# A change to a kernel

A Trainium2 kernel in Tile for eight cores. Each change is traced through the code before it is run; then its result is given, and at the end why.

## The inputs

From the reference program:

~~~python
kernel_name = 'mk_macaron_d1_jaxref_r8_d86179'
~~~

The reference program's inputs, by name, type and shape, before any split over the cores:

~~~text
L0_attn_x: bfloat16 [2, 1024, 128]
L0_attn_W_kv_down: bfloat16 [128, 128]
L0_attn_W_k_up: bfloat16 [128, 128]
L0_attn_W_v_up: bfloat16 [128, 128]
L0_attn_W_q: bfloat16 [128, 128]
L0_attn_W_q_rope: bfloat16 [128, 32]
L0_attn_W_k_rope: bfloat16 [128, 32]
L0_attn_W_o: bfloat16 [128, 128]
L0_ffn_gate_weight: bfloat16 [32, 128]
L0_ffn_gate_up_proj: bfloat16 [32, 192, 128]
L0_ffn_down_proj: bfloat16 [32, 128, 96]
~~~

## The kernel

This version passes the check below. Parts that the changes do not touch are left out, as marked.

~~~python
import numpy as np
import ml_dtypes
import concourse.bass as bass
from concourse import mybir
BF = mybir.dt.bfloat16
F = mybir.dt.float32
I32 = mybir.dt.int32
H = mybir.dt.float16
ACT = mybir.ActivationFunctionType
OP = mybir.AluOpType
AX = mybir.AxisListType
GROUPS = [list(range(8))]
P = 128
SCALE = 1.0 / float(np.sqrt(40.0))
BIG = -30000.0
SAFE = 60.0
# ... lines 17 to 20 left out
def _tables():
# ... lines 22 to 24 left out
    pcf = np.zeros((8, P, 264), np.float32)
    pcb = np.zeros((8, P, P), np.float32)
    il = np.arange(16)
# ... lines 28 to 55 left out
def ln(nc, wk, x, xn, epst, mhalf):
    st = wk.tile([P, 6], F, name="ln_st")
# ... lines 58 to 64 left out
def load(tc, s, ins, cp):
    nc = tc.nc
    pcf_h, pcb_h, cb_h = [nc.inline_tensor(a, name=n) for a, n in zip(_tables(), ("t_pcf", "t_pcb", "t_cb"))]
    s.xb = cp.tile([P, 2, P], BF, name="xb")
    s.cb = cp.tile([P, 276], BF, name="cb")
    s.pcf = cp.tile([P, 264], F, name="pcf")
# ... lines 71 to 76 left out
    s.wq = cp.tile([P, P], BF, name="wq")
    s.wqr = cp.tile([P, 32], BF, name="wqr")
    s.wop = cp.tile([P, 4, P], BF, name="wop")
    gu = ins["L0_ffn_gate_up_proj"]
    for g, eng in enumerate((nc.scalar, nc.sync)):
        eng.dma_start(out=s.wg[:, g, :, :], in_=gu[:, g * 96:(g + 1) * 96, :].rearrange("e (kj s) d -> e kj s d", s=3))
    pid = nc.sync.partition_id()
    nc.sync.dma_start(out=s.xb[:], in_=ins["L0_attn_x"].rearrange("b (i c) d -> i b c d", c=8)[:, :, bass.ds(pid, 1), :])
    s.warm = cp.tile([P, 1], F, name="warm")
# ... lines 86 to 108 left out
    s.idb = s.idt[:]
    s.onesb = s.one[:]
    s.ub = s.cb[:, 0:128]
# ... lines 112 to 114 left out
def load_late(tc, ins, s):
    wo = ins["L0_attn_W_o"].rearrange("(g h r) d -> h r g d", h=4, r=8)
    for h in range(4):
        tc.nc.sync.dma_start(out=s.wop[h * 32:h * 32 + 8, :, :], in_=wo[h])
def bcast(tc, dst, src, pat, view=None, stream=None):
    with tc.collective(replica_groups=GROUPS, shared_outs=[dst], sems=1, stream=stream) as cc:
        (recv,) = cc.sems
        n = cc.remote_dma_broadcast_einops(dst if view is None else view, src, remote_sem=recv, repeat=pat)
        cc.wait_inc(recv, n, acquire=[dst])
def route_local(nc, s, wk, ps, xnt32, mask, em, rec):
    pl = ps.tile([P, 32], F, tag="misc", name="pl")
# ... lines 126 to 129 left out
    sm = wk.tile([P, 1], F, name="sm")
# ... lines 131 to 145 left out
def route_global(nc, s, wk, ps, mall, b, em, wexp):
    pp = ps.tile([P, 32], F, tag="misc", name="pp")
    seq = [(s.lm[:, r, :], mall(r, b)) for r in range(8)]
    if b:
        seq += [(s.onesb, mall(r, 0)) for r in range(8)]
    for k, (a, m) in enumerate(seq):
        nc.tensor.matmul(pp[:], lhsT=a, rhs=m, start=(k == 0), stop=(k == len(seq) - 1))
    wkx = wk.tile([P, 32, 4], H, name="wkx")
    nc.vector.scalar_tensor_tensor(out=wkx[:], in0=pp[:, :, None].to_broadcast([P, 32, 4]), scalar=127.5, in1=em[:, :, None].to_broadcast([P, 32, 4]), op0=OP.is_lt, op1=OP.mult)
    pe = ps.tile([P, P], F, tag="misc", name="pe")
    nc.tensor.matmul(pe[:], lhsT=wkx[:].rearrange("p e k -> p (e k)"), rhs=s.idb, start=True, stop=True)
    nc.scalar.copy(out=wexp, in_=pe[:])
def chunk_w(s, gu, j):
    return s.wt[:].rearrange("p r f -> p (r f)")[:, bass.ds(gu * 24 + j, P, step=48)]
def general(tc, s, outs):
    nc = tc.nc
    with tc.sbuf_pool(name="g_c", bufs=1) as gp, tc.sbuf_pool(name="g_w", bufs=2) as wk, tc.psum_pool(name="g_ps", bufs=2) as ps:
        xt = gp.tile([P, 2, P], F, name="g_x")
        nc.vector.tensor_copy(out=xt[:], in_=s.xb[:])
        def lnt(b, xnt, xnt32=None):
            xn = wk.tile([P, P], F, name="g_xn")
            ln(nc, wk, xt[:, b, :], xn[:], None, s.mhalf[:])
            pt = ps.tile([P, P], F, tag="misc", name="g_pt")
# ... lines 169 to 172 left out
        def moe():
            mask = gp.tile([P, 2, 32], BF, name="g_mask")
            mall = gp.tile([P, 8, 2, 32], BF, name="g_mall")
            em = gp.tile([P, 2, 32], F, name="g_em")
            rec = gp.tile([P, 2], F, name="g_rec")
# ... lines 178 to 183 left out
            for b in range(2):
                wexp = wk.tile([P, P], H, name="g_wexp")
                route_global(nc, s, wk, ps, lambda r, bb: mall[:, r, bb, :], b, em[:, b, :], wexp[:])
                hw = wk.tile([P, 24, P], BF, name="g_hw")
                for j in range(24):
                    pgu = ps.tile([P, 2, P], F, tag="misc", name="g_pgu")
# ... lines 190 to 195 left out
                    nc.vector.tensor_mul(hw[:, j, :], h[:], wexp[:])
                po = ps.tile([P, P], F, tag="misc", name="g_po")
                for j in range(24):
                    nc.tensor.matmul(po[:], lhsT=hw[:, j, :], rhs=chunk_d(s, j), start=(j == 0), stop=(j == 23))
                nc.vector.scalar_tensor_tensor(out=xt[:, b, :], in0=po[:], scalar=rec[:, b:b + 1], in1=xt[:, b, :], op0=OP.mult, op1=OP.add)
        def attn():
# ... lines 202 to 204 left out
            nc.vector.reduce_sum(out=cv[:], in_=s.pcf[:, 256:264], axis=AX.X)
            nc.vector.tensor_scalar(out=iv[:], in0=iv[:], scalar1=cv[:], scalar2=-3.0e37, op0=OP.is_gt, op1=OP.mult)
            kl = gp.tile([P, 2, 2, P], H, name="g_kl")
            ql = gp.tile([P, 2, 2, P], H, name="g_ql")
            vl = gp.tile([P, 2, P], H, name="g_vl")
            ka = gp.tile([P, 8, 2, 2, P], H, name="g_ka")
            va = gp.tile([P, 8, 2, P], H, name="g_va")
            for b in range(2):
                xnt = wk.tile([P, P], H, name="g_xa")
                lnt(b, xnt[:])
                for base, dst in ((0, kl), (3, ql)):
                    pk = ps.tile([P, 3, P], F, tag="misc", name="g_pk")
                    for a in range(3):
                        nc.tensor.matmul(pk[:, a, :], lhsT=s.wkq[:, base + a, :], rhs=xnt[:], start=(a == 0), stop=(a == 2), skip_group_check=True)
                    ms = wk.tile([P, P], F, name="g_ms")
                    nk = wk.tile([P, 2, P], F, name="g_nk")
                    nc.vector.tensor_mul(ms[:], pk[:, 2, :], s.pcf[:, 128:256])
                    nc.vector.tensor_mul(nk[:], pk[:, 0:2, :], s.pcf[:, None, 0:128].to_broadcast([P, 2, P]))
                    nc.vector.tensor_add(dst[:, b], nk[:], ms[:, None, :].to_broadcast([P, 2, P]))
                pv = ps.tile([P, P], F, tag="misc", name="g_pv")
                nc.tensor.matmul(pv[:], lhsT=xnt[:], rhs=s.wv[:], start=True, stop=True)
                nc.scalar.copy(out=vl[:, b, :], in_=pv[:])
            bcast(tc, ka[:].rearrange("p r b a t -> p r (b a t)"), kl[:].rearrange("p b a t -> p (b a t)"), "R p f -> S p R f")
            bcast(tc, va[:].rearrange("p r b t -> p r (b t)"), vl[:].rearrange("p b t -> p (b t)"), "R p f -> S p R f")
            for b in range(2):
                at = wk.tile([P, 16, 32], BF, name="g_at")
                nc.vector.memset(at[:], 0.0)
                for h in range(16):
                    g, h4 = h // 4, h % 4
                    a, r0 = g // 2, (g % 2) * 64
                    qh = wk.tile([P, P], H, name="g_qh")
                    nc.vector.tensor_mul(qh[r0:r0 + 64], ql[r0:r0 + 64, b, a, :], s.mq[r0:r0 + 64, h4:h4 + 1].to_broadcast([64, P]))
                    sc = wk.tile([P, 8, P], F, name="g_sc")
                    for c4 in range(2):
                        pq = ps.tile([P, 4, P], F, tag="misc", name="g_pq")
                        nc.tensor.matmul(pq[:], lhsT=qh[r0:r0 + 64], rhs=ka[r0:r0 + 64, c4 * 4:c4 * 4 + 4, b, a, :], start=True, stop=True)
# ... lines 241 to 250 stand in the diff
                    wt = wk.tile([P, 8, P], BF, name="g_wt")
                    nc.vector.tensor_copy(out=wt[:], in_=pw[:])
                    po = ps.tile([P, 8], F, tag="misc", name="g_pav")
                    for c in range(8):
                        nc.tensor.matmul(po[:], lhsT=wt[:, c, :], rhs=va[:, c, b, h * 8:h * 8 + 8], start=(c == 0), stop=(c == 7))
                    nc.vector.reciprocal(out=sm[:], in_=sm[:])
                    nc.vector.tensor_scalar(out=at[:, h, 0:8], in0=po[:], scalar1=sm[:], scalar2=None, op0=OP.mult)
                pa = ps.tile([P, 4, P], BF, tag="misc", name="g_pa")
                for g in range(4):
                    nc.tensor.transpose(pa[:, g, :], at[:, 4 * g:4 * g + 4, :].rearrange("p a b -> p (a b)"), s.idb)
                att = wk.tile([P, 4, P], BF, name="g_att")
                nc.vector.tensor_copy(out=att[:], in_=pa[:])
                po2 = ps.tile([P, P], F, tag="misc", name="g_po2")
                for g in range(4):
# ... lines 265 to 269 left out
        for b in range(2):
            fb = wk.tile([P, P], BF, name="g_fb")
            fa = gp.tile([P, 8, P], BF, name=f"g_fa{b}")
            nc.vector.tensor_copy(out=fb[:], in_=xt[:, b, :])
            bcast(tc, fa[:], fb[:], "R p d -> S p R d")
            nc.sync.dma_start(out=outs[0][b].rearrange("(i c) d -> i c d", c=8), in_=fa[:])
def route_local(nc, s, wk, ps, xnt32, mask, em, rec):
    fin = route_mask(nc, s, wk, ps, xnt32, mask)
    fin(em, rec)
def route_mask(nc, s, wk, ps, xnt32, mask):
    pl = ps.tile([P, 32], F, tag="misc", name="pl")
    nc.tensor.matmul(pl[:], lhsT=xnt32, rhs=s.gt[:], start=True, stop=True)
    m8 = wk.tile([P, 8], F, name="m8")
    lg = wk.tile([P, 32], F, name="lg")
    rep = wk.tile([P, 32], F, name="rep")
    nc.vector.max(out=m8[:], in_=pl[:])
    nc.vector.tensor_copy(out=lg[:], in_=pl[:])
    nc.vector.match_replace(out=rep[:], in_to_replace=m8[:], in_values=lg[:], imm_value=-3.0e38)
    nc.vector.tensor_tensor(out=mask, in0=rep[:], in1=lg[:], op=OP.not_equal)
    def fin(em, rec):
        nm = wk.tile([P, 1], F, name="nm")
        th = wk.tile([P, 32], F, name="th")
        td = wk.tile([P, 32], F, name="td")
        sm = wk.tile([P, 1], F, name="sm")
        nc.vector.tensor_scalar(out=nm[:], in0=m8[:, 0:1], scalar1=-0.5, scalar2=None, op0=OP.mult)
        nc.scalar.activation(out=th[:], in_=lg[:], func=ACT.Tanh, scale=0.5, bias=nm[:])
        nc.vector.tensor_scalar(out=td[:], in0=th[:], scalar1=-1.0, scalar2=1.0, op0=OP.mult, op1=OP.add)
        nc.vector.reciprocal(out=td[:], in_=td[:])
# ... lines 298 to 310 stand in the diff
    nc.vector.scalar_tensor_tensor(out=wkx[:], in0=pp[:, :, None].to_broadcast([P, 32, 4]), scalar=127.5, in1=em[:, :, None].to_broadcast([P, 32, 4]), op0=OP.is_lt, op1=OP.mult)
    pe = ps.tile([P, P], F, tag="misc", name="pe")
    nc.tensor.matmul(pe[:], lhsT=wkx[:].rearrange("p e k -> p (e k)"), rhs=s.idb, start=True, stop=True)
    nc.scalar.copy(out=wexp, in_=pe[:])
def chunk_w(s, gu, j):
    return s.wt[j // 8][:].rearrange("p r f -> p (r f)")[:, bass.ds(gu * 8 + j % 8, P, step=16)]
# ... lines 317 to 329 stand in the diff
    nc.vector.tensor_mul(mq[:], m, cs[:, 1, :])
    nc.vector.tensor_mul(nq[:], n, cs[:, 0:1, :].to_broadcast([P, 2, P]))
    nc.vector.tensor_add(out, nq[:], mq[:, None, :].to_broadcast([P, 2, P]))
class Attention:
    def __init__(self, nc, tc, s, cp, wk, ps, cc, b, sems):
        self.nc, self.tc, self.s, self.wk, self.ps, self.cc, self.b = nc, tc, s, wk, ps, cc, b
        self.kl = cp.tile([P, 2, P], H, name=f"kl{b}")
        self.vl = cp.tile([P, P], H, name=f"vl{b}")
        self.ql = cp.tile([P, 2, P], H, name=f"ql{b}")
        self.qblk = cp.tile([P, 2, 4, P], H, name=f"qblk{b}")
# ... lines 340 to 348 stand in the diff
        for a in range(2):
            for kbs in ((0,), (1, 7), (2, 6), (3, 5)):
                self.tiles.append([(kb, a) for kb in kbs])
        self.tiles.append([(4, 0), (4, 1)])
        self.av = None
        self.live = {}
    def dsts(self):
        return [t[:] for t in (*self.kall, self.vall, self.sall)]
    def kview(self, a):
        return self.kl[:, a, :].rearrange("p (il kb) -> p kb il", kb=8)
    def send_k(self, a):
        gather(self.cc, self.sems[a], self.kall[a][:], self.kl[:, a, :], "R p f -> S p R f")
# ... lines 361 to 375 stand in the diff
            self.nc.vector.tensor_mul(self.qblk[:, a].rearrange("p h (x t) -> p h x t", t=32), self.ql[:, a, :].rearrange("p (x t) -> p x t", t=32)[:, None].to_broadcast([P, 4, 4, 32]),
# ... lines 377 to 386 stand in the diff
    def scores(self, n):
        nc, s = self.nc, self.s
        sc = self.ps.tile([P, 2, 512], F, tag="sc", name="sc", bufs=2)
        wt = self.wk.tile([P, 2, 512], BF, name="wt", bufs=3)
        lay, off = [], 0
        for kb, a in self.tiles[n]:
            nq = P - 16 * kb
            lay.append((kb, a, off, nq))
            off += 4 * nq
        for k, (kb, a, off, nq) in enumerate(lay):
            for gp in range(2):
                r = slice(64 * gp, 64 * gp + 64)
                o = sc[:, gp, off:off + 4 * nq].rearrange("p (h q) -> p h q", h=4)
                nc.tensor.matmul(o, lhsT=self.kall[a][:].rearrange("p r f -> p (r f)")[r, bass.ds(kb, P, step=8)], rhs=self.qblk[r, a, :, 16 * kb:P], start=(k == 0), stop=False, skip_group_check=True, tile_position=(64 * gp, 0))
        for k, (kb, a, off, nq) in enumerate(lay):
            for gp in range(2):
                r = slice(64 * gp, 64 * gp + 64)
                o = sc[:, gp, off:off + 4 * nq].rearrange("p (h q) -> p h q", h=4)
                nc.tensor.matmul(o[:, :, 0:16], lhsT=s.pcb[r, :], rhs=s.mrhs[r, None, :].to_broadcast([64, 4, 16]), start=False, stop=(k == len(lay) - 1), skip_group_check=True, tile_position=(64 * gp, 0))
        nc.scalar.activation(out=wt[:], in_=sc[:], func=ACT.Exp, scale=self.sct[:])
        self.live[n] = (wt, lay)
    def values(self, n):
        nc = self.nc
        wt, lay = self.live.pop(n)
        if self.av is None:
            self.av = self.ps.tile([P, 4, P], F, tag="av", name=f"av{self.b}", bufs=2)
        for k, (kb, a, off, nq) in enumerate(lay):
            for gp in range(2):
                g = 2 * a + gp
                for h in range(4):
                    nc.tensor.matmul(self.av[32 * h:32 * h + 32, g, 16 * kb:P], lhsT=self.vaug[:, kb, 4 * g + h, :], rhs=wt[:, gp, off + h * nq:off + (h + 1) * nq],
                                     start=(n == 0 and k == 0 and gp == 0), stop=(n == len(self.tiles) - 1 and k == len(lay) - 1 and gp == 1), skip_group_check=True, tile_position=(0, 32 * h))
    def finish(self, xin, xout):
        nc, s, wk = self.nc, self.s, self.wk
        t1 = wk.tile([P, 16, 32], F, name="t1")
        nc.vector.transpose(out=t1[:].rearrange("p a b -> p (a b)"), in_=self.av[:].rearrange("p a b -> p (a b)"))
        rc = wk.tile([P, 16], F, name="rc")
        nc.vector.reciprocal(out=rc[:], in_=t1[:, :, 8])
        nc.vector.tensor_mul(s.apad[:, :, 0:8], t1[:, :, 0:8], rc[:, :, None].to_broadcast([P, 16, 8]))
        at = wk.tile([P, 512], H, name="at")
        nc.vector.transpose(out=at[:], in_=s.apad[:].rearrange("p a b -> p (a b)"))
        po = self.ps.tile([P, P], F, tag="misc", name="pwo")
        for g in range(4):
            nc.tensor.matmul(po[:], lhsT=at[:, g * P:(g + 1) * P], rhs=s.wop[:, g, :], start=(g == 0), stop=(g == 3))
        nc.vector.tensor_add(xout, po[:], xin)
class Moe:
    def __init__(self, nc, s, cp, wk, ps, tag):
        self.nc, self.s, self.wk, self.ps = nc, s, wk, ps
        self.h = cp.tile([P, 24, P], H, name="h" + tag)
        self.hw = cp.tile([P, 24, P], H, name="hw" + tag)
        self.wexp = cp.tile([P, P], H, name="wexp" + tag)
        self.em = cp.tile([P, 32], F, name="em" + tag)
        self.rec = cp.tile([P, 1], F, name="rec" + tag)
        self.tag = tag
    def hidden(self, q, xnt, act=False):
        nc = self.nc
        pg = self.ps.tile([P, 2, 4, P], F, tag="sc", name="sc_gu", bufs=2)
        for gu in range(2):
            for j in range(4):
                nc.tensor.matmul(pg[:, gu, j, :], lhsT=chunk_w(self.s, gu, 4 * q + j), rhs=xnt, start=(j == 0), stop=(j == 3), skip_group_check=True)
        if act:
            sg = self.wk.tile([P, 4, P], H, name="sgh")
            uu = self.wk.tile([P, 4, P], H, name="uuh")
            nc.scalar.activation(out=sg[:], in_=pg[:, 0], func=ACT.Silu)
            nc.scalar.copy(out=uu[:], in_=pg[:, 1])
            nc.vector.tensor_mul(self.h[:, 4 * q:4 * q + 4, :], uu[:], sg[:])
        else:
# ... lines 454 to 461 stand in the diff
        for j in range(4 * q, 4 * q + 4):
            self.nc.tensor.matmul(self.po[:], lhsT=self.hw[:, j, :], rhs=chunk_d(self.s, j), start=(j == 0), stop=(j == 23))
    def add(self, xin, xout):
        self.nc.vector.scalar_tensor_tensor(out=xout, in0=self.po[:], scalar=self.rec[:], in1=xin, op0=OP.mult, op1=OP.add)
def gather(cc, sem, dst, src, pat, view=None):
    n = cc.remote_dma_broadcast_einops(dst if view is None else view, src, remote_sem=sem, repeat=pat)
    cc.wait_inc(sem, n, acquire=[dst])
def fast(tc, s, ins, outs, cp, wk, ps):
    nc = tc.nc
    s.apad = cp.tile([P, 16, 32], H, name="apad")
    x1 = cp.tile([P, P], F, name="x1")
    x2 = cp.tile([P, P], F, name="x2")
    fb = [cp.tile([P, P], BF, name=f"fb{b}") for b in range(2)]
    fa = [cp.tile([P, 8, P], BF, name=f"fa{b}") for b in range(2)]
    s.wt = [cp.tile([P, 8, 256], BF, name=f"wt{k}") for k in range(3)]
    wtl = cp.tile([P, 3, 16, 2, 8], BF, name="wtl")
# ... lines 478 to 488 stand in the diff
    def stats(x, tag):
        st = wk.tile([P, 6], F, name="ln_st")
        mv = cp.tile([P, 2], F, name="mv_" + tag)
        nc.vector.bn_stats(out=st[:], in_=x)
        nc.vector.bn_aggr(out=mv[:], in_=st[:])
        return mv
    def rstd(mv, tag):
        rs = cp.tile([P, 1], F, name="rs_" + tag)
        nc.gpsimd.tensor_scalar(out=rs[:], in0=mv[:, 1:2], scalar1=EPS, scalar2=None, op0=OP.add)
        nc.gpsimd.tensor_tensor(out=rs[:], in0=rs[:], in1=s.mhalf[:], op=OP.pow)
        return rs
    def norm(x, mv, rs):
        xn = wk.tile([P, P], F, name="xn")
        nc.vector.tensor_scalar(out=xn[:], in0=x, scalar1=mv[:, 0:1], scalar2=rs[:], op0=OP.subtract, op1=OP.mult)
        return xn
    def flip(xn):
        pt = ps.tile([P, P], F, tag="misc", name="ptx")
        nc.tensor.transpose(pt[:], xn[:], s.cf[:])
        return pt
    def f16(pt, tag, copy):
        xnt = cp.tile([P, P], H, name="xnt_" + tag)
        copy(out=xnt[:], in_=pt[:])
        return xnt
    def f32(pt, tag):
        x32 = cp.tile([P, P], F, name="x32_" + tag)
        nc.vector.tensor_copy(out=x32[:], in_=pt[:])
        return x32
    def emit(b, sem):
        gather(cc, sem, fa[b][:], fb[b][:], "R p d -> S p R d")
        nc.sync.dma_start(out=outs[0][b].rearrange("(i c) d -> i c d", c=8), in_=fa[b][:])
    a1 = Attention(nc, tc, s, cp, wk, ps, None, 1, None)
    a0 = Attention(nc, tc, s, cp, wk, ps, None, 0, None)
    shared = [t[:] for t in (*s.wt, s.dt, *mall, *fa)] + a1.dsts() + a0.dsts()
    dtl = nc.dram_tensor("down_t", [P, 3, P], BF)
    with tc.collective(replica_groups=GROUPS, shared_outs=shared, sems=16) as cc, tc.manual_schedule():
        S = list(cc.sems)
        a1.cc = a0.cc = cc
        a1.sems, a0.sems = S[8:12], S[12:16]
        load(tc, s, ins, cp)
        nc.vector.memset(s.apad[:].rearrange("p a b -> p (a b)").bitcast(F), 0.0)
        nc.vector.memset(s.wkq[:, 2, :], 0.0)
        nc.vector.memset(s.wkq[:, 5, :], 0.0)
        nc.gpsimd.memset(a1.vaug[:].rearrange("p a b c -> p (a b c)").bitcast(F), ones)
        def wflip(k, copy):
            pw = ps.tile([P, 2, 16, 8], BF, tag="misc", name="pw")
# ... lines 534 to 592 stand in the diff
                nc.tensor.matmul(pk[:, a, :], lhsT=s.wkq[:, a, :], rhs=xnt, start=(a == 0), stop=False, skip_group_check=True)
            nc.tensor.matmul(pk[:, 3, :], lhsT=xnt, rhs=s.wv[:], start=False, stop=True, skip_group_check=True)
            return pk
        def queries(xnt):
            pq = ps.tile([P, 3, P], F, tag="misc", name="pq")
            for a in range(3):
                nc.tensor.matmul(pq[:, a, :], lhsT=s.wkq[:, 3 + a, :], rhs=xnt, start=(a == 0), stop=(a == 2), skip_group_check=True)
# ... lines 600 to 656 stand in the diff
        a1.values(3)
        a1.scores(5)
# ... lines 659 to 741 stand in the diff
~~~

## The check

Each version is built for the chip and then run in the instruction-level simulator with its race detector on. The run must end, and the outputs must be finite and agree with the reference within bounds. A version can fail by a data race, a semaphore race, a deadlock, NaN or inf, wrong values, a read of memory that it has not written, or a refusal by the build. The simulator fills memory that was never written with NaN and refuses most reads of bytes that still belong to an earlier tile. Tile gives a tile its slot at its first write; tiles of one tag take their slots in the order in which the code first writes them, while other ready work may be reordered; a deadlock over slots is found when the kernel is built.

## Change 1, to the kernel above

~~~diff
--- before.py
+++ after.py
@@ -241,10 +241,10 @@
                         nc.vector.tensor_add(sc[:, c4 * 4:c4 * 4 + 4, :], pq[:], iv[:, c4 * 4:c4 * 4 + 4, :])
                     mx = wk.tile([P, 1], F, name="g_mx")
                     nc.vector.tensor_reduce(out=mx[:], in_=sc[:], axis=AX.XY, op=OP.max)
-                    nc.vector.tensor_scalar(out=mx[:], in0=mx[:], scalar1=-SCALE, scalar2=None, op0=OP.mult)
+                    nc.vector.tensor_scalar(out=mx[:], in0=mx[:], scalar1=-1.0, scalar2=None, op0=OP.mult)
                     w = wk.tile([P, 8, P], BF, name="g_w")
                     sm = wk.tile([P, 1], F, name="g_sm")
-                    nc.scalar.activation(out=w[:], in_=sc[:], func=ACT.Exp, scale=SCALE, bias=mx[:], accum_out=sm[:])
+                    nc.scalar.activation(out=w[:], in_=sc[:], func=ACT.Exp, scale=1.0, bias=mx[:], accum_out=sm[:])
                     pw = ps.tile([P, 8, P], BF, tag="misc", name="g_pw")
                     for c in range(8):
                         nc.tensor.transpose(pw[:, c, :], w[:, c, :], s.idb)
@@ -298,13 +298,15 @@
         nc.vector.scalar_tensor_tensor(out=td[:], in0=th[:], scalar=1.0, in1=td[:], op0=OP.add, op1=OP.mult)
         nc.vector.scalar_tensor_tensor(out=em, in0=td[:], scalar=1.0, in1=mask, op0=OP.mult, op1=OP.mult, accum_out=sm[:])
         nc.vector.reciprocal(out=rec, in_=sm[:])
-        nc.vector.tensor_scalar(out=rec, in0=rec, scalar1=0.5, scalar2=None, op0=OP.mult)
     return fin
 def route_global(nc, s, wk, ps, mall, b, em, wexp):
     pp = ps.tile([P, 32], F, tag="misc", name="pp")
-    seq = [(s.lm[:, r, :], mall(r, b)) for r in range(8)]
+    ms = wk.tile([P, 8, 32], BF, name="msel")
+    nc.vector.tensor_mul(ms[:], mall(slice(0, 8), b), s.ltx[:])
+    seq = [(s.ub, mall(r, b)) for r in range(8)]
     if b:
         seq += [(s.onesb, mall(r, 0)) for r in range(8)]
+    seq += [(s.idb, ms[:, r, :]) for r in range(8)]
     for k, (a, m) in enumerate(seq):
         nc.tensor.matmul(pp[:], lhsT=a, rhs=m, start=(k == 0), stop=(k == len(seq) - 1))
     wkx = wk.tile([P, 32, 4], H, name="wkx")
@@ -317,13 +319,12 @@
 def chunk_d(s, j):
     return s.dt[:, (j % 8) * 3 + j // 8, :]
 def rope_k(nc, wk, cs, n, m, out):
-    eng = nc.vector
     ms = wk.tile([P, P], H, name="ms")
     nk = wk.tile([P, 2, P], H, name="nk")
-    eng.tensor_mul(ms[:], m, cs[:, 1, :])
-    eng.tensor_mul(nk[:], n, cs[:, 0:1, :].to_broadcast([P, 2, P]))
+    nc.vector.tensor_mul(ms[:], m, cs[:, 1, :])
+    nc.vector.tensor_mul(nk[:], n, cs[:, 0:1, :].to_broadcast([P, 2, P]))
     for a in range(2):
-        eng.tensor_add(out(a), nk[:, a, :].rearrange("p (kb il) -> p kb il", il=16), ms[:].rearrange("p (kb il) -> p kb il", il=16))
+        nc.vector.tensor_add(out(a), nk[:, a, :].rearrange("p (kb il) -> p kb il", il=16), ms[:].rearrange("p (kb il) -> p kb il", il=16))
 def rope_q(nc, wk, cs, n, m, out):
     mq = wk.tile([P, P], H, name="mq")
     nq = wk.tile([P, 2, P], H, name="nq")
@@ -340,9 +341,9 @@
         self.kall = [cp.tile([P, 8, P], H, name=f"kall{b}{a}") for a in range(2)]
         self.vall = cp.tile([P, 8, P], H, name=f"vall{b}")
         self.vaug = cp.tile([P, 8, 16, 32], H, name=f"vaug{b}")
-        self.st = cp.tile([P, 2], F, name=f"st{b}")
-        self.sall = cp.tile([P, 8, 2], F, name=f"sall{b}")
-        self.ok = cp.tile([P, 1], F, name=f"ok{b}")
+        self.st = cp.tile([P, 4], F, name=f"st{b}")
+        self.sall = cp.tile([P, 8, 4], F, name=f"sall{b}")
+        self.smx = cp.tile([P, 4], F, name=f"smx{b}")
         self.sct = cp.tile([P, 1], F, name=f"sct{b}")
         self.sems = sems
         self.tiles = []
@@ -361,15 +362,16 @@
     def send_v(self):
         gather(self.cc, self.sems[2], self.vall[:], self.vl[:].rearrange_multi_partition("(kb il) d -> kb il d", il=16), "R kb il d -> S R il kb d",
                view=self.vall[:].rearrange_multi_partition("(r il) kb d -> r il kb d", il=16))
-    def square(self):
-        nc = self.nc
-        sq = self.wk.tile([P, 4, P], BF, name="sq")
-        nc.vector.tensor_mul(sq[:, 0:2, :], self.kl[:], self.kl[:])
-        nc.vector.tensor_mul(sq[:, 2:4, :], self.ql[:], self.ql[:])
+    def square(self, k):
+        if k == 0:
+            self.sq = self.wk.tile([P, 4, P], BF, name="sq")
+        src = (self.kl, self.ql)[k]
+        self.nc.gpsimd.tensor_mul(self.sq[:, 2 * k:2 * k + 2, :], src[:], src[:])
+    def norms(self):
         self.pn = self.ps.tile([P, 4, P], F, tag="misc", name="pn")
-        nc.tensor.matmul(self.pn[:], lhsT=self.s.onesb, rhs=sq[:], start=True, stop=True)
+        self.nc.tensor.matmul(self.pn[:], lhsT=self.s.onesb, rhs=self.sq[:], start=True, stop=True)
     def send_stats(self):
-        self.nc.vector.tensor_reduce(out=self.st[:], in_=self.pn[:].rearrange("p (k a) t -> p k a t", k=2), axis=AX.XY, op=OP.max)
+        self.nc.vector.tensor_reduce(out=self.st[:, 0:2], in_=self.pn[:].rearrange("p (k a) t -> p k a t", k=2), axis=AX.XY, op=OP.max)
         gather(self.cc, self.sems[3], self.sall[:], self.st[:], "R p f -> S p R f")
     def spread_q(self):
         for a in range(2):
@@ -377,10 +379,8 @@
                                       self.s.mqx.rearrange("p (h t) -> p h t", t=32)[:, :, None, :].to_broadcast([P, 4, 4, 32]))
     def bound(self):
         nc = self.nc
-        smx = self.wk.tile([P, 2], F, name="smx")
-        nc.vector.tensor_reduce(out=smx[:], in_=self.sall[:].rearrange("p r f -> p f r"), axis=AX.X, op=OP.max)
-        nc.vector.tensor_mul(self.ok[:], smx[:, 0:1], smx[:, 1:2])
-        nc.vector.tensor_scalar(out=self.sct[:], in0=self.ok[:], scalar1=SAFE * SAFE * 40.0, scalar2=SCALE, op0=OP.is_le, op1=OP.mult)
+        nc.vector.tensor_reduce(out=self.smx[:], in_=self.sall[:].rearrange("p r f -> p f r"), axis=AX.X, op=OP.max)
+        nc.vector.tensor_scalar(out=self.sct[:], in0=self.smx[:, 0:1], scalar1=self.smx[:, 1:2], scalar2=SAFE * SAFE, op0=OP.mult, op1=OP.is_le)
     def fill_v(self):
         for half in range(2):
             self.nc.gpsimd.tensor_copy(out=self.vaug[:, 4 * half:4 * half + 4, :, 0:8], in_=self.vall[:, 4 * half:4 * half + 4, :].rearrange("p k (h r) -> p k h r", r=8))
@@ -454,8 +454,8 @@
             sg = self.wk.tile([P, 4, P], F, name="sg")
             nc.scalar.activation(out=sg[:], in_=pg[:, 0], func=ACT.Silu)
             nc.vector.tensor_mul(self.h[:, 4 * q:4 * q + 4, :], pg[:, 1], sg[:])
-    def weigh(self, q):
-        self.nc.vector.tensor_mul(self.hw[:, 4 * q:4 * q + 4, :], self.h[:, 4 * q:4 * q + 4, :], self.wexp[:, None, :].to_broadcast([P, 4, P]))
+    def weigh(self, q, pool=False):
+        (self.nc.gpsimd if pool else self.nc.vector).tensor_mul(self.hw[:, 4 * q:4 * q + 4, :], self.h[:, 4 * q:4 * q + 4, :], self.wexp[:, None, :].to_broadcast([P, 4, P]))
     def down(self, q):
         if q == 0:
             self.po = self.ps.tile([P, P], F, tag="misc", name="po")
@@ -478,11 +478,11 @@
     s.dt = cp.tile([P, 24, P], BF, name="dt")
     dtp = cp.tile([P, 3, P], BF, name="dtp")
     s.gt = cp.tile([P, 32], F, name="gt")
-    s.lm = cp.tile([P, 8, P], BF, name="lm")
+    s.ltx = cp.tile([P, 8, 32], BF, name="ltx")
     s.wkq = cp.tile([P, 6, P], H, name="wkq")
     s.wv = cp.tile([P, P], H, name="wv")
-    mask = [cp.tile([P, 34], BF, name=f"mask{k}") for k in range(2)]
-    mall = [cp.tile([P, 8, 34], BF, name=f"mall{k}") for k in range(2)]
+    mask = [cp.tile([P, 32], BF, name=f"mask{k}") for k in range(2)]
+    mall = [cp.tile([P, 8, 32], BF, name=f"mall{k}") for k in range(2)]
     m1, m3 = (Moe(nc, s, cp, wk, ps, k) for k in "13")
     at = {}
     ones = float(np.array([0x3C003C00], np.uint32).view(np.float32)[0])
@@ -534,59 +534,56 @@
             for g in range(2):
                 nc.tensor.transpose(pw[:, g, :, :].rearrange("p a b -> p (a b)"), s.wg[:, g, k, :], s.idb)
             copy(out=wtl[:, k].rearrange("p e g j -> p g e j"), in_=pw[:])
+            gather(cc, S[k], s.wt[k][:], wtl[:, k].rearrange("p e g j -> p (e g j)"), "R p f -> S p R f")
         wflip(0, nc.vector.tensor_copy)
         mva = stats(s.xb[:, 0, :], "a")
-        gather(cc, S[0], s.wt[0][:], wtl[:, 0].rearrange("p e g j -> p (e g j)"), "R p f -> S p R f")
         rsa = rstd(mva, "a")
         wflip(1, nc.scalar.copy)
-        mvc = stats(s.xb[:, 1, :], "c")
-        gather(cc, S[1], s.wt[1][:], wtl[:, 1].rearrange("p e g j -> p (e g j)"), "R p f -> S p R f")
-        rsc = rstd(mvc, "c")
-        xa = norm(s.xb[:, 0, :], mva, rsa)
-        pt = flip(xa)
-        x32a = f32(pt, "a")
-        xnta = f16(pt, "a", nc.scalar.copy)
-        wflip(2, nc.vector.tensor_copy)
-        gather(cc, S[2], s.wt[2][:], wtl[:, 2].rearrange("p e g j -> p (e g j)"), "R p f -> S p R f")
+        wflip(2, nc.scalar.copy)
         pg = ps.tile([P, 32], BF, tag="misc", name="pg")
         nc.tensor.transpose(pg[:], s.gw[:], s.idb[0:32, 0:32])
         nc.scalar.copy(out=s.gt[:], in_=pg[:])
-        fin1 = route_mask(nc, s, wk, ps, x32a[:], mask[0][:, 0:32])
-        nc.gpsimd.memset(mask[0][:, 32:34], 0.0)
-        gather(cc, S[4], mall[0][:], mask[0][:], "R p e -> S p R e")
-        xc = norm(s.xb[:, 1, :], mvc, rsc)
+        mvc = stats(s.xb[:, 1, :], "c")
+        rsc = rstd(mvc, "c")
         dnv = s.dn[:].rearrange("p e f -> p (e f)")
         pd = ps.tile([P, 3, P], BF, tag="misc", name="pd")
         for k in range(3):
             nc.tensor.transpose(pd[:, k, :], dnv[:, bass.ds(k, P, step=3)], s.idb)
-        nc.scalar.copy(out=dtp[:], in_=pd[:])
-        nc.sync.dma_start(out=dtl[:, :, :], in_=dtp[:])
-        load_late(tc, ins, s)
-        fin1(m1.em[:], m1.rec[:])
+        nc.scalar.mul(out=dtp[:], in_=pd[:], mul=0.5)
         wdt = cp.tile([P, P], BF, name="wdt")
         pw = ps.tile([P, P], BF, tag="misc", name="pwd")
         nc.tensor.transpose(pw[:], s.wd[:], s.idb)
         nc.scalar.copy(out=wdt[:], in_=pw[:])
+        xa = norm(s.xb[:, 0, :], mva, rsa)
+        pt = flip(xa)
+        xnta = f16(pt, "a", nc.scalar.copy)
+        x32a = f32(pt, "a")
+        xc = norm(s.xb[:, 1, :], mvc, rsc)
+        nc.sync.dma_start(out=dtl[:, :, :], in_=dtp[:])
+        load_late(tc, ins, s)
+        fin1 = route_mask(nc, s, wk, ps, x32a[:], mask[0][:])
+        m1.hidden(0, xnta[:])
+        nc.gpsimd.tensor_copy(out=s.ltx[:], in_=s.pcf[:, 256:264, None].to_broadcast([P, 8, 32]))
+        gather(cc, S[4], mall[0][:], mask[0][:], "R p e -> S p R e")
         pc = flip(xc)
         xntc = f16(pc, "c", nc.scalar.copy)
         pf = ps.tile([P, 288], F, tag="misc", name="pf")
         nc.tensor.matmul(pf[:], lhsT=wdt[:], rhs=s.up[:], start=True, stop=True)
         kv = s.wkq[:].rearrange("p a (c r) -> p a c r", r=64)
-        m1.hidden(0, xnta[:])
+        nc.gpsimd.tensor_scalar(out=kv[:, 3:5, :, 0:32], in0=s.wq[:].rearrange("p (a c r) -> p a c r", a=2, c=2), scalar1=SCALE, scalar2=None, op0=OP.mult)
+        for a in range(2):
+            nc.gpsimd.tensor_scalar(out=kv[:, 3 + a, :, 32:64], in0=s.wqr[:, None, :].to_broadcast([P, 2, 32]), scalar1=SCALE, scalar2=None, op0=OP.mult)
+        nc.gpsimd.tensor_scalar(out=kv[:, 5, :, 32:48], in0=s.wqr[:, None, 16:32].to_broadcast([P, 2, 16]), scalar1=-SCALE, scalar2=None, op0=OP.mult)
+        nc.gpsimd.tensor_scalar(out=kv[:, 5, :, 48:64], in0=s.wqr[:, None, 0:16].to_broadcast([P, 2, 16]), scalar1=SCALE, scalar2=None, op0=OP.mult)
+        cs = s.pcf[:, 0:256].rearrange("p (k t) -> p k t", k=2)
+        cs16 = cp.tile([P, 2, P], H, name="cs16")
+        nc.gpsimd.tensor_copy(out=cs16[:], in_=cs)
         nc.scalar.copy(out=kv[:, 0:2, :, 0:32], in_=pf[:, 0:128].rearrange("p (a c r) -> p a c r", a=2, c=2))
         nc.scalar.copy(out=kv[:, 0:2, :, 32:64], in_=pf[:, None, None, 256:288].to_broadcast([P, 2, 2, 32]))
         nc.vector.tensor_scalar(out=kv[:, 2, :, 32:48], in0=pf[:, None, 272:288].to_broadcast([P, 2, 16]), scalar1=-1.0, scalar2=None, op0=OP.mult)
         nc.vector.tensor_copy(out=kv[:, 2, :, 48:64], in_=pf[:, None, 256:272].to_broadcast([P, 2, 16]))
         nc.vector.tensor_copy(out=s.wv[:], in_=pf[:, 128:256])
-        nc.gpsimd.tensor_copy(out=kv[:, 3:5, :, 0:32], in_=s.wq[:].rearrange("p (a c r) -> p a c r", a=2, c=2))
-        for a in range(2):
-            nc.gpsimd.tensor_copy(out=kv[:, 3 + a, :, 32:64], in_=s.wqr[:, None, :].to_broadcast([P, 2, 32]))
-        nc.gpsimd.tensor_scalar(out=kv[:, 5, :, 32:48], in0=s.wqr[:, None, 16:32].to_broadcast([P, 2, 16]), scalar1=-1.0, scalar2=None, op0=OP.mult)
-        nc.gpsimd.tensor_copy(out=kv[:, 5, :, 48:64], in_=s.wqr[:, None, 0:16].to_broadcast([P, 2, 16]))
-        gather(cc, S[3], s.dt[:], dtl[:, :, :].rearrange("(q j) k d -> q (j k) d", j=8), "R q a d -> S R q a d", view=s.dt[:].rearrange_multi_partition("(r q) a d -> r q a d", q=16))
-        cs = s.pcf[:, 0:256].rearrange("p (k t) -> p k t", k=2)
-        cs16 = cp.tile([P, 2, P], H, name="cs16")
-        nc.gpsimd.tensor_copy(out=cs16[:], in_=cs)
+        fin1(m1.em[:], m1.rec[:])
         def keys(xnt):
             pk = ps.tile([P, 4, P], F, tag="misc", name="pk")
             for a in range(3):
@@ -600,57 +597,68 @@
             return pq
         m1.hidden(1, xnta[:])
         pk = keys(xntc[:])
-        pk16 = cp.tile([P, 4, P], H, name="pk16")
-        nc.scalar.copy(out=pk16[:], in_=pk[:])
+        pk16 = cp.tile([P, 3, P], H, name="pk16")
+        nc.scalar.copy(out=pk16[:], in_=pk[:, 0:3, :])
+        nc.scalar.copy(out=a1.vl[:], in_=pk[:, 3, :])
         pq = queries(xntc[:])
         pq16 = cp.tile([P, 3, P], H, name="pq16")
         nc.scalar.copy(out=pq16[:], in_=pq[:])
-        nc.gpsimd.tensor_copy(out=a1.vl[:], in_=pk16[:, 3, :])
-        a1.send_v()
         rope_k(nc, wk, cs16, pk16[:, 0:2, :], pk16[:, 2, :], a1.kview)
+        gather(cc, S[3], s.dt[:], dtl[:, :, :].rearrange("(q j) k d -> q (j k) d", j=8), "R q a d -> S R q a d", view=s.dt[:].rearrange_multi_partition("(r q) a d -> r q a d", q=16))
         a1.send_k(0)
         a1.send_k(1)
-        m1.hidden(2, xnta[:])
+        a1.send_v()
+        a1.square(0)
+        m1.hidden(2, xnta[:], act=True)
         rope_q(nc, wk, cs16, pq16[:, 0:2, :], pq16[:, 2, :], a1.ql[:])
-        a1.square()
+        a1.square(1)
+        nc.vector.tensor_reduce(out=a1.st[:, 2:4], in_=wtl[:].rearrange("p s e g j -> p g (s e) j"), axis=AX.XY, op=OP.max, apply_absolute_value=True)
         m1.hidden(3, xnta[:])
+        a1.norms()
         a1.send_stats()
-        for r in range(8):
-            nc.vector.scalar_tensor_tensor(out=s.lm[:, r, :], in0=s.idb, scalar=s.pcf[:, 256 + r:257 + r], in1=s.ub, op0=OP.mult, op1=OP.add)
+        route_global(nc, s, wk, ps, lambda r, _: mall[0][:, r, :], 0, m1.em[:], m1.wexp[:])
         m1.hidden(4, xnta[:], act=True)
-        route_global(nc, s, wk, ps, lambda r, _: mall[0][:, r, 0:32], 0, m1.em[:], m1.wexp[:])
-        m1.hidden(5, xnta[:], act=True)
+        m1.weigh(0)
+        m1.weigh(1, pool=True)
+        m1.hidden(5, xnta[:])
+        nc.scalar.activation(out=s.warm[:], in_=s.warm[:], func=ACT.Exp)
         a1.spread_q()
+        m1.weigh(2)
+        m1.weigh(3, pool=True)
+        m1.weigh(4)
+        m1.weigh(5)
+        a1.bound()
+        for q in range(4):
+            m1.down(q)
+        a1.scores(0)
+        m1.down(4)
+        m1.down(5)
+        a1.scores(1)
         a1.fill_v()
-        for q in range(6):
-            m1.weigh(q)
-        a1.bound()
-        a1.scores(0)
-        a1.scores(1)
-        for q in range(6):
-            m1.down(q)
         m1.add(s.xb[:, 0, :], x1[:])
         mvd = stats(x1[:], "d")
         rsd = rstd(mvd, "d")
         nc.gpsimd.memset(a0.vaug[:].rearrange("p a b c -> p (a b c)").bitcast(F), ones)
         a1.values(0)
         a1.scores(2)
-        a1.values(1)
         xd = norm(x1[:], mvd, rsd)
         pt = flip(xd)
         xntd = f16(pt, "d", nc.vector.tensor_copy)
-        a1.scores(3)
+        a1.values(1)
         pk = keys(xntd[:])
         pq = queries(xntd[:])
-        a1.values(2)
-        nc.vector.tensor_copy(out=a0.vl[:], in_=pk[:, 3, :])
+        nc.scalar.copy(out=a0.vl[:], in_=pk[:, 3, :])
+        a1.scores(3)
+        rope_k(nc, wk, cs, pk[:, 0:2, :], pk[:, 2, :], a0.kview)
         a0.send_v()
-        rope_k(nc, wk, cs, pk[:, 0:2, :], pk[:, 2, :], a0.kview)
         a0.send_k(0)
         a0.send_k(1)
+        a0.square(0)
+        a1.values(2)
+        rope_q(nc, wk, cs, pq[:, 0:2, :], pq[:, 2, :], a0.ql[:])
+        nc.vector.tensor_mul(a0.sq[:, 2:4, :], a0.ql[:], a0.ql[:])
+        a0.norms()
         a1.scores(4)
-        rope_q(nc, wk, cs, pq[:, 0:2, :], pq[:, 2, :], a0.ql[:])
-        a0.square()
         a0.send_stats()
         a0.spread_q()
         a0.fill_v()
@@ -659,83 +667,84 @@
         a1.values(4)
         a1.scores(6)
         a1.values(5)
+        a1.scores(7)
+        a1.values(6)
+        a1.scores(8)
         a0.bound()
         a0.scores(0)
-        a1.values(6)
+        a1.values(7)
         a0.scores(1)
+        a1.values(8)
+        mn = cp.tile([P, 4], F, name="mn")
+        fine0 = cp.tile([P, 1], F, name="fine0")
+        fine = cp.tile([P, 1], I32, name="fine")
+        wsq = cp.tile([P, 2], F, name="wsq")
+        ones32 = cp.tile([P, P], F, name="ones32")
+        def filled(k):
+            pc = ps.tile([P, 32], F, tag="misc", name="pc")
+            for r in range(8):
+                nc.tensor.matmul(pc[:], lhsT=s.onesb, rhs=mall[k][:, r, :], start=(r == 0), stop=(r == 7))
+            nc.vector.tensor_reduce(out=mn[:, k:k + 1], in_=pc[:], axis=AX.X, op=OP.min)
+        nc.gpsimd.memset(ones32[:], 1.0)
         for n in range(9):
             a0.values(n)
             if n < 7:
                 a0.scores(n + 2)
-            elif n == 7:
-                a1.scores(7)
-        nc.vector.tensor_reduce(out=mask[1][:, 32:34], in_=wtl[:].rearrange("p s e g j -> p g (s e) j"), axis=AX.XY, op=OP.max, apply_absolute_value=True)
+            if n == 1:
+                a1.finish(s.xb[:, 1, :], fb[1][:])
+                emit(1, S[7])
+            if n == 3:
+                filled(0)
+                nc.vector.tensor_mul(wsq[:], a1.smx[:, 2:4], a1.smx[:, 2:4])
+            if n == 5:
+                pw2 = ps.tile([P, 2], F, tag="misc", name="pw2")
+                nc.tensor.matmul(pw2[:], lhsT=ones32[:], rhs=wsq[:], start=True, stop=True)
+                nc.vector.tensor_copy(out=wsq[:], in_=pw2[:])
+                nc.vector.tensor_mul(mn[:, 2:3], a0.sct[:], a1.sct[:])
+                nc.vector.tensor_scalar(out=mn[:, 3:4], in0=wsq[:, 0:1], scalar1=wsq[:, 1:2], scalar2=(60000.0 / 128.0) ** 2, op0=OP.mult, op1=OP.is_le)
+                nc.vector.tensor_mul(mn[:, 2:3], mn[:, 2:3], mn[:, 3:4])
+                nc.vector.scalar_tensor_tensor(out=fine0[:], in0=mn[:, 0:1], scalar=127.5, in1=mn[:, 2:3], op0=OP.is_ge, op1=OP.mult)
+        nc.scalar.activation(out=s.warm[:], in_=s.warm[:], func=ACT.Silu)
         a0.finish(x1[:], x2[:])
         mve = stats(x2[:], "e")
         rse = rstd(mve, "e")
-        a1.scores(8)
-        a1.values(7)
-        a1.values(8)
         xe = norm(x2[:], mve, rse)
         pt = flip(xe)
         xnte = f16(pt, "e", nc.scalar.copy)
         x32e = f32(pt, "e")
-        fin3 = route_mask(nc, s, wk, ps, x32e[:], mask[1][:, 0:32])
+        fin3 = route_mask(nc, s, wk, ps, x32e[:], mask[1][:])
         gather(cc, S[5], mall[1][:], mask[1][:], "R p e -> S p R e")
         m3.hidden(0, xnte[:])
+        m3.hidden(1, xnte[:], act=True)
         fin3(m3.em[:], m3.rec[:])
-        a1.finish(s.xb[:, 1, :], fb[1][:])
-        emit(1, S[7])
-        m3.hidden(1, xnte[:])
-        m3.hidden(2, xnte[:], act=True)
-        m3.hidden(3, xnte[:])
-        route_global(nc, s, wk, ps, lambda r, _: mall[1][:, r, 0:32], 0, m3.em[:], m3.wexp[:])
+        m3.hidden(2, xnte[:])
+        route_global(nc, s, wk, ps, lambda r, _: mall[1][:, r, :], 0, m3.em[:], m3.wexp[:])
+        m3.hidden(3, xnte[:], act=True)
         m3.weigh(0)
+        m3.weigh(1, pool=True)
+        filled(1)
+        m3.weigh(2)
+        m3.hidden(4, xnte[:], act=True)
         m3.down(0)
-        m3.hidden(4, xnte[:], act=True)
-        m3.weigh(1)
-        m3.weigh(2)
         m3.down(1)
         m3.down(2)
+        m3.weigh(3)
+        nc.vector.tensor_scalar(out=fine[:], in0=mn[:, 1:2], scalar1=127.5, scalar2=fine0[:], op0=OP.is_ge, op1=OP.mult)
         m3.hidden(5, xnte[:])
-        m3.weigh(3)
+        m3.down(3)
         m3.weigh(4)
-        m3.down(3)
         m3.weigh(5)
         m3.down(4)
         m3.down(5)
         m3.add(x2[:], fb[0][:])
         emit(0, S[6])
-        mn = cp.tile([P, 4], F, name="mn")
-        bad = cp.tile([P, 1], I32, name="bad")
-        for k in range(2):
-            pc = ps.tile([P, 32], F, tag="misc", name="pc")
-            for r in range(8):
-                nc.tensor.matmul(pc[:], lhsT=s.onesb, rhs=mall[k][:, r, 0:32], start=(r == 0), stop=(r == 7))
-            nc.vector.tensor_reduce(out=mn[:, k:k + 1], in_=pc[:], axis=AX.X, op=OP.min)
-        wm = cp.tile([P, 2], F, name="wm")
-        wsq = cp.tile([P, 2], F, name="wsq")
-        nc.vector.tensor_reduce(out=wm[:], in_=mall[1][:, :, 32:34].rearrange("p r k -> p k r"), axis=AX.X, op=OP.max)
-        nc.vector.tensor_mul(wsq[:], wm[:], wm[:])
-        pw2 = ps.tile([P, 2], F, tag="misc", name="pw2")
-        ones32 = cp.tile([P, P], F, name="ones32")
-        nc.gpsimd.memset(ones32[:], 1.0)
-        nc.tensor.matmul(pw2[:], lhsT=ones32[:], rhs=wsq[:], start=True, stop=True)
-        nc.vector.tensor_copy(out=wsq[:], in_=pw2[:])
-        nc.vector.tensor_tensor(out=mn[:, 0:1], in0=mn[:, 0:1], in1=mn[:, 1:2], op=OP.min)
-        nc.vector.tensor_mul(mn[:, 1:2], wsq[:, 0:1], wsq[:, 1:2])
-        nc.vector.tensor_tensor(out=mn[:, 2:3], in0=a0.ok[:], in1=a1.ok[:], op=OP.max)
-        nc.vector.tensor_scalar(out=mn[:, 0:1], in0=mn[:, 0:1], scalar1=127.5, scalar2=None, op0=OP.is_ge)
-        nc.vector.scalar_tensor_tensor(out=mn[:, 0:1], in0=mn[:, 1:2], scalar=(60000.0 / 128.0) ** 2, in1=mn[:, 0:1], op0=OP.is_le, op1=OP.mult)
-        nc.vector.scalar_tensor_tensor(out=mn[:, 0:1], in0=mn[:, 2:3], scalar=SAFE * SAFE * 40.0, in1=mn[:, 0:1], op0=OP.is_le, op1=OP.mult)
-        nc.vector.tensor_scalar(out=bad[:], in0=mn[:, 0:1], scalar1=0.5, scalar2=None, op0=OP.is_lt)
-    return bad
+    return fine
 def kernel(tc, ins, outs):
     nc = tc.nc
     with tc.sbuf_pool(name="cp", bufs=1) as cp:
         with tc.sbuf_pool(name="wk", bufs=2) as wk, tc.psum_pool(name="ps", bufs=2) as ps:
             s = S()
-            bad = fast(tc, s, ins, outs, cp, wk, ps)
-        flag = nc.values_load(bad[0:1, 0:1], min_val=0, max_val=1)
-        with tc.If(flag > 0):
+            fine = fast(tc, s, ins, outs, cp, wk, ps)
+        flag = nc.values_load(fine[0:1, 0:1], min_val=0, max_val=1)
+        with tc.If(flag < 1):
             general(tc, s, outs)
~~~

### Trace

**Step 1. The hunks, in order.**
- `general`: `mx` is scaled by -1.0 and the Exp uses scale 1.0.
- `fin`: the 0.5 on `rec` is gone.
- `route_global`: `s.lm` is replaced by `ms` (wk tile "msel" [P,8,32]), `s.ub`, `s.idb` and `s.ltx`.
- `rope_k`: only the engine alias is removed.
- `Attention.__init__`: `st` goes from [P,2] to [P,4], `sall` to [P,8,4]; `ok` is replaced by `smx` [P,4].
- `square` is split by k and moved to gpsimd; `norms` is new; `send_stats` reduces into `st[:, 0:2]`.
- `bound`: `smx` is kept, and `sct` is 0 or 1.
- `weigh` gains `pool`.
- `fast`: `ltx` replaces `lm`; masks shrink from 34 to 32 columns.
- Main body: gathers, rope, routing, `down`, `scores`, `a1.finish`, `filled` are reordered; `dtp` is scaled by 0.5; the q weights are scaled by SCALE; `fine` replaces `bad`.
- `kernel`: the If tests `flag < 1`.

**Step 2. Does moving SCALE keep the scores?** `kv[:, 3:5, :, 0:32]`, `kv[:, 3 + a, :, 32:64]` and the two halves of `kv[:, 5]` all carry SCALE, with the sign -SCALE in 32:48 as before. Rope is linear, so `ql` is SCALE times the old one. In `general`, `sc` is then already scaled, and -1.0 with scale 1.0 gives the same softmax. In `bound` the old test was |k|²|q|² <= 3600·40; with |q|² divided by 40 it is <= 3600, which is `SAFE * SAFE`. `sct` becomes 1.0, where it was SCALE. The mask term joins the scores before the Exp and is now larger in size, so masked weights stay zero. The values agree.

**Step 3. The factor 0.5.** `nc.scalar.mul(out=dtp[:], in_=pd[:], mul=0.5)` halves the down weights, an exact operation in bf16 for ordinary values. Both `Moe.add` and `general` multiply `po`, built from `chunk_d`, by `rec`. One halving remains on each path.

**Step 4. Routing prefix.** The old `lm[:, r, :]` was `idb * pcf[256+r] + ub`. Its product with a mask is the mask times the per-partition column plus `ub.T @ mask`. The new sequence has eight `ub` matmuls and eight `idb` matmuls on `mall * ltx`. `ltx` is a broadcast of `pcf[:, 256:264]`, written by gpsimd from SBUF before the first `route_global`. The lambdas accept a slice: `mall[0][:, 0:8, :]` is [P,8,32] and `mall[:, 0:8, b, :]` in `general` is also [P,8,32]. Start and stop fall on the first and last of 16 (24 for b=1). No reader of `s.lm` remains in the printed lines.

**Step 5. Does the misc tag, with two slots, cycle?** First writes in order: pw, pw, pw, pg, pd, pwd, ptx, pl, ptx, pf, pk, pq, pn, pp, pe, po. `pe` takes the slot of `pn`, whose reader is in `send_stats`, before `route_global`. `po` takes the slot of `pp`, already read by `wkx`. Between `m1.down(0)` and `m1.add` no other misc tile is written. Then ptx, pk (after `po` is read by `m1.add`), pq, pn (after `rope_k` read pk), pwo at n=1, pc at n=3, pw2 at n=5, pwo, ptx, pl, pp, pe, pc, po. Each predecessor two places back is read earlier in the code. Banks: misc 2, sc 2×2, av 2, total 8.

**Step 6. The wt ring of three.** Score number 9 (`a0.scores(0)`) reuses the slot of `a1` 6, and `a1.values(6)` stands before it. `a0.scores(1)` reuses that of 7, after `a1.values(7)`. `a0.scores(2)` reuses that of 8, after `a1.values(8)`. In the loop n=0, 3 and 6, `a0.values(n)` precedes `a0.scores(n + 2)`, which needs the slot of n-1. The ring holds.

**Step 7. Engine legality.** Gpsimd's inputs in the added lines are `kl`, `ql`, `h`, `wexp`, `wq`, `wqr`, `pcf`: all SBUF. The PSUM reads of pf, pk, pq go to scalar and vector, which suits the Trainium skill's PSUM page: GpSimd cannot touch PSUM. The `vl` copy now goes by scalar from `pk[:, 3, :]`.

**Step 8. Who writes the widened `st`?** Columns 0 and 1 come from `out=self.st[:, 0:2]`, for both attention objects. Columns 2 and 3 come from one line only: `nc.vector.tensor_reduce(out=a1.st[:, 2:4], in_=wtl[:]...)`. It names `a1`. For `a1` it stands before `a1.send_stats()`, so the 16 bytes per partition sent are all written.

For `a0` the sequence is `a0.square(0)`, `rope_q`, the multiply into `a0.sq[:, 2:4, :]`, `a0.norms()`, `a0.send_stats()`. Inside it, `st[:, 0:2]` is reduced and then `gather(..., self.sall[:], self.st[:], ...)` reads all four columns. Nothing printed writes `a0.st[:, 2:4]`: the memsets in `fast` cover `apad`, `wkq`, both `vaug` and `ones32`. Could an omitted line do it? The body of `Attention` and of `fast` is all printed or in the diff, and the omitted parts of `load` run with `s`, `ins` and `cp`, without the attention objects. `st0` is in the pool `cp` with bufs=1 and a name of its own, so no other tile of that tag filled it.

**Step 9. Following the bytes.** Eight bytes per partition of `a0.st` were never written and hold NaN in the simulator. The remote broadcast reads them on every core and carries them into `a0.sall[:, r, 2:4]` for each r. `a0.bound()` then reduces `sall` over r for all four f, so `a0.smx[:, 2:4]` would be NaN. `sct` uses columns 0 and 1 only, and `wsq` uses `a1.smx[:, 2:4]`. The outputs would therefore not be touched by this NaN, so the failure does not depend on values reaching the output: it is the read itself, at the DMA or at latest at the reduce.

**Step 10. The remaining places.** `wsq` from `a1.smx[:, 2:4]` is fully written; `mn[:, 2:3]`, `mn[:, 3:4]`, `mn[:, 0:1]` are written before `fine0`, and `mn[:, 1:2]` by `filled(1)` before `fine`. `fine` is 1 when all tests hold, and `flag < 1` runs `general`; the sense agrees. Semaphores S[0] to S[15] each still serve one gather. `s.apad` is now written by `a1.finish` and later by `a0.finish`, both tracked tile accesses.

**Step 11. Weighing.** One fault was found: `a0.st[:, 2:4]` is read by the gather without a writer, on every schedule and every core. The forecast is a refused read of never-written memory; the nearest other label is the NaN that those bytes hold, which would show on the way and not in an output.

Verdict before the run: it reads memory that it has not written, or goes out of bounds (chance of passing: 7 in 100).

### Result

The version read memory that it had not written, or went out of bounds.

~~~text
concourse.bass_interp.WorkerFailure: Worker process crashed during simulation: 1 (exit code 1), 2 (exit code 1), 3 (exit code 1), 6 (exit code 1), 7 (exit code 1), 8 (exit code 1)
Worker 1 raised RuntimeError: Attempt to read data for sbuf tensor st0_154 (id: 57) accessed memory that's partially uninitialized
(The other workers' errors are in this exception's `raised`, and on stderr.)
~~~

## Trying a fix

Step 8 of the trace found this fault. The message's `st0_154` is `a0.st`, and "partially uninitialized" fits its unwritten `a0.st[:, 2:4]`, read by the gather in `a0.send_stats()`. Worker 1's line is the only one shown. A single memset supplies the missing bytes.

~~~diff
--- before.py
+++ after.py
@@ -530,4 +530,5 @@
         nc.vector.memset(s.wkq[:, 5, :], 0.0)
         nc.gpsimd.memset(a1.vaug[:].rearrange("p a b c -> p (a b c)").bitcast(F), ones)
+        nc.gpsimd.memset(a0.st[:, 2:4], 0.0)
         def wflip(k, copy):
             pw = ps.tile([P, 2, 16, 8], BF, tag="misc", name="pw")
~~~

The memset fills columns 2 and 3, and the reduction in `a0.send_stats()` fills 0 and 1, so the gather reads four written columns. The zeros reach only `a0.sall[:, r, 2:4]` and, through it, `a0.smx[:, 2:4]`, which no printed line uses. No tile is added, so space is unchanged, and the memset precedes the send in the code. The remaining risk is a second fault that the early stop hid, in the reordered sends or in the numbers. Chance of passing: 85 in 100.

The patched version passed the check.

The run confirms that `a0.st[:, 2:4]` was the only fault the check met; the patched version was not run on a chip. The patch cures it: the bytes that the send reads are now written. It gives up no part of the change, at the price of one small Pool instruction. Reducing `wtl` into `a0.st[:, 2:4]`, as is done for `a1`, would supply them as well.

## Why change 1 failed

The deciding rule is the check's: the bytes that a gather like this one sends must be written before they are read, whether or not the value is used later. Before the change `st` had two columns, and the one reduction in `send_stats` wrote both for either object.

By the code, the fault would not change the outputs on a chip: the stale bytes travel to `sall` and `smx`, the maximum is taken separately per column, and no result uses columns 2 and 3 of `a0.smx`. The memset removes the unwritten read that the check refuses; by the same code it changes no output on a chip.

The trace in hindsight. Step 8 decided it. Step 9 left open whether the send or the later reduction would be refused; the message settles that it was a read of `a0.st`, and `send_stats` holds its only printed reader. That the outputs stay clean rests on the code alone.

The last sentence of step 4 is false as worded. The first `def route_global` still stands in the printed kernel, no hunk touches it, and it still reads `s.lm[:, r, :]`. It does no harm, because the second `def route_global` replaces it before any call.

Step 8's remark on the omitted part of `load` rested on its printed signature.

To carry over. When a buffer that each of two instances of a class has is widened and sent whole, check that each instance writes every new column before its send, not only the instance whose new values are used.
